# A change to a kernel

A Trainium2 kernel in Tile for eight cores. Each change is traced through the code before it is run; then its result is given, and at the end why.

## The inputs

From the reference program:

~~~python
kernel_name = 'mk_conv_preact_d1_conv_nchw768_fd60a1'
_drawn_inputs = setup_float32
def setup_float32(seed: int = 0):
    np.random.seed(seed)
    _w = jnp.asarray
    def _rec_inputs():
        import jax
        import jax.numpy as jnp
        _gk = jax.random.key(0)
        x = -0.0001538 + 1 * jax.random.normal(jax.random.fold_in(_gk, 1), (8, 768, 32, 32), jnp.float32)
        return x
    x = _rec_inputs()
    def _L0_conv_setup():
        import jax, jax.numpy as jnp
        import numpy as np
        N_HEADS = 12
        D_EMBED = 768
        D_HEAD = D_EMBED // N_HEADS
        key = jax.random.key(0)
        k1, k2, k3, k4, k5 = jax.random.split(key, 5)
        b, c, h, w = (8, D_EMBED, 32, 32)
        scale = 1.0 / np.sqrt(D_EMBED)
        return {'x': jax.random.normal(k1, (b, c, h, w), dtype=jnp.float32), 'in_proj_w': jax.random.normal(k2, (3 * D_EMBED, D_EMBED), dtype=jnp.float32) * scale, 'in_proj_b': jax.random.normal(k3, (3 * D_EMBED,), dtype=jnp.float32) * 0.02, 'out_proj_w': jax.random.normal(k4, (D_EMBED, D_EMBED), dtype=jnp.float32) * scale, 'out_proj_b': jax.random.normal(k5, (D_EMBED,), dtype=jnp.float32) * 0.02}
    _L0_conv_all = _L0_conv_setup()
    _L0_conv_in = {k: v for k, v in _L0_conv_all.items() if k in ('in_proj_w', 'in_proj_b', 'out_proj_w', 'out_proj_b', )}
    del _L0_conv_all
    return {
        "x": x,
        "L0_conv_in_proj_w": _L0_conv_in["in_proj_w"],
        "L0_conv_in_proj_b": _L0_conv_in["in_proj_b"],
        "L0_conv_out_proj_w": _L0_conv_in["out_proj_w"],
        "L0_conv_out_proj_b": _L0_conv_in["out_proj_b"],
    }
def setup_float32(seed=0):
    import zlib
    import numpy as np
    out = dict(_drawn_inputs(seed))
    spreads = {}
    factors = {'L0_conv_in_proj_b': 2.841, 'L0_conv_out_proj_b': 2.783}
    for name, (base, spread) in spreads.items():
        noise = np.random.default_rng([zlib.crc32(name.encode()), seed]).standard_normal(out[name].shape)
        drawn = base * np.exp(spread * noise) if base else spread * noise
        out[name] = jnp.asarray(drawn.astype(out[name].dtype))
    for name, factor in factors.items():
        out[name] = (out[name] * factor).astype(out[name].dtype)
    return out
def setup_inputs():
    return {k: jnp.asarray(v).astype(jnp.bfloat16) for k, v in setup_float32(0).items()}
~~~

## The kernel

This version passes the check below.

~~~python
from collections import deque
import concourse.bass as bass
from concourse import mybir
from concourse.libnrt import (
    PhysicalAddress,
    get_dma_mask_from_physical,
    logical_to_physical_core_id,
)
from concourse.masks import make_identity
F32 = mybir.dt.float32
BF16 = mybir.dt.bfloat16
AF = mybir.ActivationFunctionType
ALU = mybir.AluOpType
ET = mybir.EngineType
AX = mybir.AxisListType
NB, C, S = 8, 768, 1024
NCT = 6
NH, HD = 12, 64
NHP = 6
NKT = 8
QC = 256
NQC = S // QC
NU = 4
RING = 6
EPS = 1e-5
GC = C // 32
SAFE = 2.0**60
SQ_J = (2, 4, 5)
DVE_J = (0, 1, 3)
NWARM = (16, 2, 8)
ORDER = """k0 q00 k1 q10 k2 q20 v00 v10 v20 v30 k3 q30 k4 q40 k5 q50 v01 v11 v21 v31 q01 q11 q21 q31 q41 q51"""
WREADY = (0.0, 3.0, 10.0, 17.0)
FLIPS = {}
def input_shard_spec():
    return {}
def kernel(tc, ins, outs):
    nc = tc.nc
    x_d = ins["x"]
    w_in = ins["L0_conv_in_proj_w"]
    b_in = ins["L0_conv_in_proj_b"]
    w_out = ins["L0_conv_out_proj_w"]
    b_out = ins["L0_conv_out_proj_b"]
    out = outs[0]
    const = tc.sbuf_pool(name="const", bufs=1)
    with (
        const as const,
        tc.sbuf_pool(name="pring", bufs=RING) as pring,
        tc.sbuf_pool(name="work", bufs=2) as work,
        tc.tile_pool(name="recvd", bufs=1, space=bass.MemoryType.DRAM) as dpool,
        tc.psum_pool(name="psum", bufs=4) as psum,
    ):
        xt = const.tile([128, NCT, S], BF16, name="xt")
        xn = const.tile([128, NCT, S], BF16, name="xn")
        wt = const.tile([128, NCT, 3 * C], BF16, name="wt")
        wot = const.tile([128, NHP, NCT, 128], BF16, name="wot")
        kt = const.tile([128, NHP, S], BF16, name="kt")
        raw = const.tile([128, 14, C], BF16, name="raw")
        flag_r = const.tile([128, 7, 2 + QC], BF16, name="flag_r")
        qt = const.tile([128, NHP, S], BF16, name="qt")
        va = const.tile([128, NKT, NH, HD + 1], BF16, name="va")
        ident = const.tile([128, 128], BF16, name="ident")
        member = const.tile([32, C], BF16, name="member")
        same = const.tile([128, NCT, 3, 128], F32, name="same")
        bias_b = const.tile([24, 128], BF16, name="bias_b")
        bias = const.tile([128, 24], F32, name="bias")
        stats = const.tile([128, NCT, 2, 6], F32, name="stats")
        pst = const.tile([128, NCT, 2], F32, name="pst")
        gst = const.tile([128, NCT, 2], F32, name="gst")
        gsb = const.tile([128, NCT], F32, name="gsb")
        rstd = const.tile([128, NCT], F32, name="rstd")
        mhalf = const.tile([128, NCT], F32, name="mhalf")
        nbias = const.tile([128, NCT], F32, name="nbias")
        junk = const.tile([128, 512], BF16, name="junk")
        nc.vector.memset(junk[:], 1.0)
        nc.vector.memset(mhalf[:], -0.5)
        rall = const.tile([128, NQC * NHP, 4], F32, name="rall")
        pid = nc.scalar.partition_id()
        x_v = x_d.rearrange("b (j p) h w -> b p j (h w)", p=128)
        for j in range(NCT):
            nc.scalar.dma_start(out=xt[:, j, :], in_=x_v[bass.ds(pid, 1), :, j, :].rearrange("b p s -> (b p) s"))
        for o0 in (C, 0, 2 * C):
            for j in range(NCT):
                nc.sync.dma_start_transpose(out=wt[:, j, o0 : o0 + C], in_=w_in[o0 : o0 + C, j * 128 : (j + 1) * 128])
        for hp in range(NHP):
            nc.sync.dma_start_transpose(out=wot[:, hp, :, :].rearrange("p j o -> p (j o)"),
                                        in_=w_out[:, hp * 128 : (hp + 1) * 128])
        nc.gpsimd.dma_start(out=bias_b[0:18, :], in_=b_in.rearrange("(t p) -> t p", p=128))
        nc.gpsimd.dma_start(out=bias_b[18:24, :], in_=b_out.rearrange("(t p) -> t p", p=128))
        nc.gpsimd.memset(member[:], 1.0)
        nc.gpsimd.affine_select(out=member[:], in_=member[:], pattern=[[1, C]], compare_op=ALU.is_ge,
                                fill=0.0, base=0, channel_multiplier=-GC)
        nc.gpsimd.affine_select(out=member[:], in_=member[:], pattern=[[-1, C]], compare_op=ALU.is_ge,
                                fill=0.0, base=GC - 1, channel_multiplier=GC)
        make_identity(nc, ident[:])
        nc.gpsimd.memset(va[:, :, :, HD : HD + 1], 1.0)
        rows = (slice(0, 64), slice(64, 128))
        sync = mybir.DependencyInfo(mybir.DependencyClass.Sync, mybir.DependencyReason.DATA)
        def mm2(ks, a, lhsT, rhs, first, last):
            yield from passes(((0, ks), (1, ks)), a, lhsT, rhs, lambda p, k: p == 0 and first(k),
                              lambda p, k: p == 1 and last(k))
        def passes(seq, a, lhsT, rhs, first, last):
            fin = []
            was = None
            for p, ks in seq:
                if was is not None:
                    yield
                if was not in (None, p):
                    n = nc.tensor.nop()
                    for m in fin:
                        tc.add_manual_dep(n.ins, m.ins.name, sync, reason="row tiles swap banks")
                was = p
                for k in ks:
                    fin = []
                    for r in range(2):
                        b = r ^ p
                        fin.append(nc.tensor.matmul(a(k, b), lhsT=lhsT(k, r, b), rhs=rhs(k, r, b),
                                                    start=first(p, k), stop=last(p, k)))
        def mm6(a, n, lhsT, rhs):
            yield from mm2(range(NCT), lambda k, b: a[:, b, 0:n], lhsT, rhs, lambda k: k == 0, lambda k: k == NCT - 1)
        turns = [0]
        def turn():
            turns[0] += 1
            return {"tag": f"ps{turns[0] % 4}", "bufs": 1}
        def acc_tile():
            return psum.tile([128, 2, 512], F32, name="acc", **turn())
        def acc_tile_b():
            return psum.tile([128, 2, 1024], BF16, name="accb", **turn())
        def channel_stats(j):
            for h in range(2):
                nc.vector.bn_stats(stats[:, j, h, :], xt[:, j, h * 512 : (h + 1) * 512])
            nc.vector.bn_aggr(pst[:, j, :], stats[:, j, :, :].rearrange("p a b -> p (a b)"))
            nc.vector.scalar_tensor_tensor(pst[:, j, 1:2], pst[:, j, 0:1], pst[:, j, 0:1], pst[:, j, 1:2], ALU.mult, ALU.add)
        def group_stats(g, j):
            for i in range(max(j - 1, 0), min(j + 2, NCT)):
                nc.tensor.matmul(g[:, i, :], lhsT=same[:, j, i - j + 1, :], rhs=pst[:, j, :],
                                 start=j == 0 and i == 0, stop=j == NCT - 1 and i == NCT - 1)
        def group_scales(g):
            nc.vector.tensor_copy(gst[:], g[:])
            nc.vector.scalar_tensor_tensor(gsb[:], gst[:, :, 0], -1.0, gst[:, :, 0], ALU.mult, ALU.mult)
            nc.vector.scalar_tensor_tensor(gsb[:], gst[:, :, 1], EPS, gsb[:], ALU.add, ALU.add)
            nc.gpsimd.tensor_tensor(rstd[:], gsb[:], mhalf[:], ALU.pow)
            nc.vector.scalar_tensor_tensor(nbias[:], gst[:, :, 0], -1.0, rstd[:], ALU.mult, ALU.mult)
        def proj_k(hp):
            a = acc_tile()
            yield from mm6(a, 512,
                lambda j, r, b: wt[rows[r], j, C + hp * 128 : C + (hp + 1) * 128],
                lambda j, r, b: xn[rows[r], j, b * 512 : (b + 1) * 512])
            nc.vector.tensor_scalar(kt[:, hp, :], a[:].rearrange("p b s -> p (b s)"), bias[:, 6 + hp : 7 + hp], None, ALU.add)
        def proj_q(hp, half):
            a = acc_tile()
            s0 = half * 512
            yield from mm6(a, QC,
                lambda j, r, b: wt[rows[r], j, hp * 128 : (hp + 1) * 128],
                lambda j, r, b: xn[rows[r], j, s0 + b * QC : s0 + (b + 1) * QC])
            nc.vector.tensor_scalar(qt[:, hp, s0 : s0 + 512].rearrange("p (b s) -> p b s", b=2), a[:, :, 0:QC],
                                    bias[:, hp : hp + 1], None, ALU.add)
        def proj_v(st, half):
            a = acc_tile()
            o0 = 2 * C + half * 384
            yield from mm6(a, 384,
                lambda j, r, b: xn[rows[r], j, (st + b) * 128 : (st + b + 1) * 128],
                lambda j, r, b: wt[rows[r], j, o0 : o0 + 384])
            nc.vector.tensor_copy(va[:, st : st + 2, half * 6 : half * 6 + 6, 0:HD],
                                  a[:, :, 0:384].rearrange("p b (h d) -> p b h d", d=HD))
        ptiles = {}
        def score_unit(step, u):
            c, hp = step
            if u == 0:
                ptiles[step] = pring.tile([128, NU, 2, 2 * QC], BF16, name="pt", tag="pt")
            s = psum.tile([128, 2, 512], F32, name="sc", **turn())
            for k in range(2):
                for h in range(2):
                    nc.tensor.matmul(
                        s[:, h, k * QC : (k + 1) * QC],
                        lhsT=kt[rows[h], hp, (2 * u + k) * 128 : (2 * u + k + 1) * 128],
                        rhs=qt[rows[h], hp, c * QC : (c + 1) * QC], start=True, stop=True)
            nc.scalar.activation(ptiles[step][:, u, :, :], s[:, :, :], AF.Exp, scale=0.125)
        o_t = {}
        def av(step):
            c, hp = step
            if c not in o_t:
                o_t[c] = work.tile([128, 2, C], BF16, name="o_t", tag="o_t", bufs=NQC)
            p = ptiles.pop(step)
            a = acc_tile()
            early = NKT - 2 if step == (NQC - 1, NHP - 1) else NKT
            k1 = [(h, k) for h in range(2) for k in range(early)]
            k2 = [(h, k) for h in range(2) for k in range(early, NKT)]
            seq = ((0, k1), (1, k1), (1, k2), (0, k2)) if k2 else ((0, k1), (1, k1))
            yield from passes(seq,
                lambda i, b: a[:, b, i[0] * 65 : (i[0] + 1) * 65],
                lambda i, r, b: p[rows[r], i[1] // 2, i[0], (i[1] % 2) * QC + b * 128 : (i[1] % 2) * QC + (b + 1) * 128],
                lambda i, r, b: va[rows[r], i[1], 2 * hp + i[0], :],
                lambda q, i: q == 0 and i == (0, 0), lambda q, i: q == seq[-1][0] and i == seq[-1][1][-1])
            av4 = a[:, :, 0:130].rearrange("p q (h d) -> p q h d", d=65)
            rr = rall[:, c * NHP + hp, :].rearrange("p (q h) -> p q h", q=2)
            nc.vector.reciprocal(rr, av4[:, :, :, 64])
            if c == 0 and not coll:
                nc.vector.tensor_copy(gate[:], rall[:, c * NHP + hp, 0:1])
                open_collective(0)
            nc.vector.tensor_tensor(
                o_t[c][:, :, hp * 128 : (hp + 1) * 128].rearrange("p q (h d) -> p q h d", d=HD),
                av4[:, :, :, 0:64], rr.unsqueeze(3).to_broadcast([128, 2, 2, 64]), ALU.mult)
        ot_t = {}
        ot_last = []
        def otrans(c, hps):
            if c not in ot_t:
                ot_t[c] = work.tile([128, NHP, QC], BF16, name="ot_t", tag="ot_t")
            a = acc_tile_b()
            for k, hp in enumerate(hps):
                for q in range(2):
                    for r in range(2):
                        col = (k * 2 + q) * 64
                        nc.tensor.transpose(
                            a[:, r, col : col + 64], o_t[c][rows[r], q, hp * 128 : (hp + 1) * 128], ident[rows[r], rows[r]])
            for k, hp in enumerate(hps):
                ot_last[:] = [nc.vector.tensor_scalar(
                    ot_t[c][:, hp, :].rearrange("p (q r s) -> p r q s", q=2, r=2),
                    a[:, :, k * 128 : (k + 1) * 128].rearrange("p r (q s) -> p r q s", q=2),
                    bias[:, 12 + hp : 13 + hp], None, ALU.add)]
        y_t = {}
        def new_y(c):
            y_t[c] = work.tile([128, 2 + NCT * QC], BF16, name="y_t", tag="y_t")
        order = []
        def after(a, b):
            tc.add_manual_dep(a.ins, b.ins.name, sync, reason="order on the engine")
        def outproj(c, jp):
            if jp == 0:
                new_y(c)
            a = acc_tile()
            yield from mm6(a, QC,
                lambda hp, r, b: wot[rows[r], hp, 2 * jp + b, :],
                lambda hp, r, b: ot_t[c][rows[r], hp, :])
            emit_y(c, jp, a)
        def last_av(hold):
            c = NQC - 1
            new_y(c)
            hold[:] = [acc_tile()]
            part = outproj_part(c, hold[0], ((0, range(3)), (0, range(3, NHP - 1)), (1, range(NHP - 1))))
            g = av((c, NHP - 1))
            for k in (g, g, g, part, g):
                next(k, None)
            hold.append(part)
        def last_otrans(hps, hold):
            c = NQC - 1
            next(hold[1])
            otrans(c, hps)
            next(hold[1], None)
            make_flags(ot_last[0])
        def outproj_late(c, hold):
            yield from outproj_part(c, hold[0], ((1, (NHP - 1,)), (0, (NHP - 1,))))
            flagged = order[-1]
            emit_y(c, 0, hold[0])
            after(order[1], flagged)
        def outproj_part(c, a, seq):
            yield from passes(seq, lambda hp, b: a[:, b, 0:QC],
                lambda hp, r, b: wot[rows[r], hp, b, :],
                lambda hp, r, b: ot_t[c][rows[r], hp, :],
                lambda p, hp: p == 0 and hp == 0, lambda p, hp: p == 0 and hp == NHP - 1)
        def emit_y(c, jp, a):
            for b in range(2):
                j = 2 * jp + b
                order.append(nc.vector.scalar_tensor_tensor(
                    y_t[c][:, 2 + j * QC : 2 + (j + 1) * QC], a[:, b, 0:QC], bias[:, 18 + j : 19 + j],
                    xt[:, j, c * QC : (c + 1) * QC], ALU.add, ALU.add))
        out_v = out.rearrange("b (j p) h w -> b p j (h w)", p=128)
        recv_d = dpool.tile([128, 7, NCT * QC], BF16, name="recv_d")
        raw_r = raw[:].rearrange("p (r a) c -> p r (a c)", r=7)
        wt_r = wt[:].rearrange("p j o -> p (j o)")[:, 0 : 7 * NCT * QC].rearrange("p (r a) -> p r a", r=7)
        recvs = [recv_d[:], raw_r, raw_r, wt_r]
        flag2 = const.tile([128, 2], F32, name="flag2")
        flags = const.tile([128, 16], F32, name="flags")
        flag_i = const.tile([1, 1], mybir.dt.int32, name="flag_i")
        ones = const.tile([128, 1], F32, name="ones")
        gate = const.tile([128, 1], F32, name="gate")
        nc.gpsimd.memset(flags[:], 0.0)
        nc.gpsimd.memset(ones[:], 1.0)
        coll = []
        def open_collective(c):
            last = c == NQC - 1
            cm = tc.collective(replica_groups=[list(range(8))], shared_outs=[recvs[c]] + [flag_r[:]] * last + [gate[:]] * (c == 0),
                               sems=NCT if last else 3, alternate_barrier_sems=True)
            coll[:] = [cm, cm.__enter__()]
        def close_collective():
            coll[0].__exit__(None, None, None)
        def to_root(sem, src, dst, store):
            cc = coll[1]
            for arm in tc.SwitchCoreId([ET.Pool, ET.SP], n=256):
                rank = arm.logical % 8
                root_l = arm.logical - rank
                def phys(lg):
                    return logical_to_physical_core_id(lg, arm.node_id_4, trn_type="TRN2")
                if rank:
                    pa = PhysicalAddress.from_phys(phys(root_l), node_id=arm.node_id_4)
                    mask = get_dma_mask_from_physical(arm.pa.phys, pa.phys)
                    cc.remote_dma(dst[:, rank - 1, :], src, remote_sem=sem,
                                  pid=pa.pnc, routing_id=pa.rid, dma_engine_mask=mask)
                else:
                    n = sum(
                        bin(get_dma_mask_from_physical(phys(root_l + r), arm.pa.phys)).count("1")
                        for r in range(1, 8)
                    )
                    cc.wait_entry_barrier(synchronizes=[dst])
                    cc.wait_inc(sem, n, acquire=[dst])
                    store()
        def gather(c, si, j0, nj):
            y = y_t[c]
            first = c == NQC - 1 and j0 == 0
            dst = flag_r[:] if first else recvs[c][:, :, j0 * QC : (j0 + nj) * QC]
            src = y[:, 2 + j0 * QC - 2 * first : 2 + (j0 + nj) * QC]
            def store():
                ov = out_v[:, :, j0 : j0 + nj, c * QC : (c + 1) * QC]
                nc.sync.dma_start(out=ov[0], in_=y[:, 2 + j0 * QC : 2 + (j0 + nj) * QC].rearrange("p (j s) -> p j s", j=nj))
                for j in range(nj):
                    nc.sync.dma_start(out=ov[1:8, :, j, :].rearrange("r p s -> p r s"),
                                      in_=dst[:, :, 2 * first + j * QC : 2 * first + (j + 1) * QC])
                if first:
                    nc.gpsimd.tensor_copy(flags[:, 0:14].rearrange("p (r t) -> p r t", r=7), dst[:, :, 0:2])
                    nc.gpsimd.tensor_copy(flags[:, 14:16], y[:, 0:2])
            to_root(coll[1].sems[si], src, dst, store)
        def make_flags(behind):
            r = rall[:].rearrange("p a b -> p (a b)")
            f = y_t[NQC - 1]
            for k, (op, cmp, bound) in enumerate(((ALU.max, ALU.is_gt, SAFE), (ALU.min, ALU.is_lt, 1.0 / SAFE))):
                after(nc.vector.tensor_reduce(flag2[:, k : k + 1], r, AX.X, op), behind)
                order[:] = [nc.vector.tensor_scalar(f[:, k : k + 1], flag2[:, k : k + 1], bound, None, cmp)]
        def exact():
            for sec in range(3):
                nc.sync.dma_start(out=raw[:, 0:NCT, :], in_=w_in[sec * C : (sec + 1) * C, :].rearrange("(t p) c -> p t c", p=128))
                for t in range(NCT):
                    a = psum.tile([128, NCT, 128], BF16, name="xa", **turn())
                    for j in range(NCT):
                        nc.tensor.transpose(a[:, j, :], raw[:, t, j * 128 : (j + 1) * 128], ident[:])
                    nc.vector.tensor_copy(wt[:, :, sec * C + t * 128 : sec * C + (t + 1) * 128], a[:])
            with tc.For_i(0, NB, 1) as b:
                nc.sync.dma_start(out=xt[:], in_=x_v[bass.ds(b, 1)].rearrange("b p j s -> (b p) j s"))
                g = psum.tile([128, NCT, 2], F32, name="xg", **turn())
                for j in range(NCT):
                    channel_stats(j)
                    group_stats(g, j)
                group_scales(g)
                for j in range(NCT):
                    nc.vector.tensor_scalar(xn[:, j, :], xt[:, j, :], rstd[:, j : j + 1], nbias[:, j : j + 1], ALU.mult, ALU.add)
                for hp in range(NHP):
                    for dst, o0, bi in ((qt, 0, 0), (kt, C, 6)):
                        a = acc_tile()
                        for h in range(2):
                            for j in range(NCT):
                                nc.tensor.matmul(a[:, h, :], lhsT=wt[:, j, o0 + hp * 128 : o0 + (hp + 1) * 128],
                                                 rhs=xn[:, j, h * 512 : (h + 1) * 512], start=j == 0, stop=j == NCT - 1)
                        nc.vector.tensor_scalar(dst[:, hp, :], a[:].rearrange("p b s -> p (b s)"),
                                                bias[:, bi + hp : bi + hp + 1], None, ALU.add)
                for t in range(NKT):
                    a = acc_tile()
                    for h in range(2):
                        for j in range(NCT):
                            nc.tensor.matmul(a[:, h, 0:384], lhsT=xn[:, j, t * 128 : (t + 1) * 128],
                                             rhs=wt[:, j, 2 * C + h * 384 : 2 * C + (h + 1) * 384],
                                             start=j == 0, stop=j == NCT - 1)
                    nc.vector.tensor_copy(va[:, t, :, 0:HD].rearrange("p (a h) d -> p a h d", a=2),
                                          a[:, :, 0:384].rearrange("p a (h d) -> p a h d", d=HD))
                for c in range(NQC):
                    o = work.tile([128, 2, C], BF16, name="xo", tag="o_t", bufs=NQC)
                    for q in range(2):
                        for hd in range(NH):
                            hp, rw = hd // 2, rows[hd % 2]
                            s = acc_tile()
                            s0 = c * QC + q * 128
                            for h in range(2):
                                nc.tensor.matmul(s[:, h, :], lhsT=qt[rw, hp, s0 : s0 + 128],
                                                 rhs=kt[rw, hp, h * 512 : (h + 1) * 512], start=True, stop=True)
                            m = work.tile([128, 4], F32, name="xm", tag="xm")
                            nc.vector.tensor_reduce(m[:, 0:1], s[:].rearrange("p a b -> p (a b)"), AX.X, ALU.max)
                            nc.vector.tensor_scalar(m[:, 1:2], m[:, 0:1], -0.125, None, ALU.mult)
                            p = pring.tile([128, 2, S], BF16, name="xp", tag="pt")
                            nc.scalar.activation(p[:, 0, :], s[:].rearrange("p a b -> p (a b)"), AF.Exp,
                                                 scale=0.125, bias=m[:, 1:2], accum_out=m[:, 2:3])
                            nc.vector.reciprocal(m[:, 3:4], m[:, 2:3])
                            a = psum.tile([128, NKT, 128], BF16, name="xpt", **turn())
                            for k in range(NKT):
                                nc.tensor.transpose(a[:, k, :], p[:, 0, k * 128 : (k + 1) * 128], ident[:])
                            nc.vector.tensor_copy(p[:, 1, :], a[:].rearrange("p k q -> p (k q)"))
                            u = psum.tile([128, HD], F32, name="xu", **turn())
                            for k in range(NKT):
                                nc.tensor.matmul(u[:], lhsT=p[:, 1, k * 128 : (k + 1) * 128], rhs=va[:, k, hd, 0:HD],
                                                 start=k == 0, stop=k == NKT - 1)
                            nc.vector.tensor_scalar(o[:, q, hd * HD : (hd + 1) * HD], u[:], m[:, 3:4], None, ALU.mult)
                    ot = work.tile([128, NHP, QC], BF16, name="xot", tag="ot_t")
                    for hp in range(NHP):
                        a = psum.tile([128, QC], BF16, name="xoa", **turn())
                        for q in range(2):
                            nc.tensor.transpose(a[:, q * 128 : (q + 1) * 128], o[:, q, hp * 128 : (hp + 1) * 128], ident[:])
                        nc.vector.tensor_scalar(ot[:, hp, :], a[:], bias[:, 12 + hp : 13 + hp], None, ALU.add)
                    y = work.tile([128, NCT, QC], BF16, name="xy", tag="y_t")
                    for j in range(NCT):
                        a = psum.tile([128, QC], F32, name="xya", **turn())
                        for hp in range(NHP):
                            nc.tensor.matmul(a[:], lhsT=wot[:, hp, j, :], rhs=ot[:, hp, :],
                                             start=hp == 0, stop=hp == NHP - 1)
                        nc.vector.scalar_tensor_tensor(y[:, j, :], a[:], bias[:, 18 + j : 19 + j],
                                                       xt[:, j, c * QC : (c + 1) * QC], ALU.add, ALU.add)
                    nc.sync.dma_start(out=out_v[bass.ds(b, 1), :, :, c * QC : (c + 1) * QC].rearrange("b p j s -> (b p) j s"),
                                      in_=y[:])
        def plan():
            P = 0.263
            static = []
            ready = {}
            def add(key, deps, cost, dve, fn, *a):
                static.append((key, deps, cost, dve, lambda: fn(*a)))
            def add_k(hp):
                add(("k", hp), [("wk", 0)], 12 * P, 1.2, proj_k, hp)
            def add_q(hp, c):
                add(("q", hp, c), [("wq", 0)], 6 * P, 0.65, proj_q, hp, c)
            def add_v(st, half):
                add(("v", st, half), [("wv", 0)], 9 * P, 0.9, proj_v, st, half)
            ready.update({("wk", 0): WREADY[0], ("wq", 0): WREADY[1], ("wv", 0): WREADY[2], ("wo", 0): WREADY[3]})
            for w in ORDER.split():
                n = [int(d) for d in w if d.isdigit()]
                if w[0] == "k":
                    add_k(*n)
                elif w[0] == "q":
                    add_q(*n)
                elif w[0] == "v":
                    add_v(2 * n[0], n[1])
            steps = [(c, hp) for c in range(NQC) for hp in range(NHP)]
            units = deque()
            cand = []
            avq = []
            post = deque()
            t = 0.0
            dve_free = 0.0
            act = [0.0]
            ps = [0.0] * 4
            nps = 0
            AHEAD = 1
            av_done = 0
            decision = 0
            extra = 0
            av_left = {c: set(range(NHP)) for c in range(NQC)}
            issued_steps = 0
            ACT = 0.92
            BLOCK, BLOCK_US, QUEUE = 256, 3.65, 35
            LAT = 0.25
            def unit_at(s, u):
                c, hp = s
                if u == 0 and issued_steps - av_done >= RING:
                    return None
                r = [ready.get(("q", hp, c // 2)), ready.get(("k", hp))]
                return None if None in r else max(r + [ps[nps % 4], act[0] - AHEAD])
            def deps_at(deps, slot=True):
                r = [ready.get(d) for d in deps]
                return None if None in r else max(r + [ps[nps % 4]] * slot)
            hist = deque([(0, -4.0), (14, 0.0)], maxlen=40)
            block = -0.35
            def pe(cost, n):
                nonlocal t, block
                i0 = hist[-1][0]
                edge = -(-(i0 + 1) // BLOCK) * BLOCK
                if edge <= i0 + n:
                    frac = (edge - i0) / n
                    at = t + frac * cost
                    seq = at
                    for (a, ta), (b, tb) in zip(hist, list(hist)[1:] + [(edge, at)]):
                        if a <= edge - QUEUE <= b:
                            seq = ta + (tb - ta) * (edge - QUEUE - a) / max(b - a, 1)
                    block = max(seq, block + BLOCK_US)
                    t += max(0.0, block + 0.05 - at)
                t += cost
                hist.append((i0 + n, t))
            def size(key):
                if key in (("av", NQC - 1, NHP - 1), ("ot", NQC - 1, 2)):
                    return 140 if key[0] == "av" else 36
                return {"av": 128, "ot": 24, "wv": 24}.get(key[0] if isinstance(key, tuple) else key, 48)
            def issue_unit():
                nonlocal issued_steps, nps
                s, u = units.popleft()
                if u == 0:
                    issued_steps += 1
                score_unit(s, u)
                pe(P, 8)
                act[0] = max(act[0], t + LAT) + ACT
                ps[nps % 4] = act[0] + LAT
                nps += 1
                if u == NU - 1:
                    avq.append((act[0] + LAT, s))
            def next_unit():
                nonlocal extra
                if not units:
                    for s in steps:
                        if s[0] and ("k", NHP - 1) not in ready and extra >= 7:
                            break
                        if s[0] == NQC - 1 and steps[0][0] < s[0]:
                            break
                        r = unit_at(s, 0)
                        if r is not None and r <= max(t, ps[nps % 4], act[0] - AHEAD):
                            units.extend((s, u) for u in range(NU))
                            steps.remove(s)
                            extra += s[0] > 0
                            break
                        if r is not None:
                            cand.append(r)
                return unit_at(*units[0]) if units else None
            def start(item):
                nonlocal nps
                key, cost, dve, fn = item
                g = fn()
                if key == "late":
                    slot = hold_slot.pop()
                else:
                    slot = nps % 4
                    ps[slot] = 1e9
                    nps += 1
                if key == ("av", NQC - 1, NHP - 1):
                    hold_slot.append(slot)
                    slot = nps % 4
                    ps[slot] = 1e9
                    nps += 1
                if key == "late":
                    finish((item, slot, g))
                    return None
                if g is None:
                    pe(cost, size(key))
                    done(item, slot)
                    return None
                next(g)
                pe(cost / 2, size(key) / 2)
                return item, slot, g
            def done(item, slot):
                nonlocal dve_free
                dve_free = max(dve_free, t + LAT) + item[2]
                ps[slot] = dve_free + LAT
                key = item[0]
                if isinstance(key, tuple):
                    ready[key] = (dve_free - item[2] + 0.33 if key[0] == "ot" else dve_free) + LAT
                if isinstance(key, tuple) and key[0] == "av":
                    c, hp = key[1:]
                    av_left[c].remove(hp)
                    if c == NQC - 1:
                        post_last(hp)
                    elif not av_left[c] & set(range(hp // 3 * 3, hp // 3 * 3 + 3)):
                        post_half(c, hp // 3, not av_left[c])
            def finish(run):
                item, slot, g = run
                for _ in g:
                    pass
                pe(item[1] / 2, size(item[0]) / 2 + 1)
                done(item, slot)
            hold = []
            hold_slot = []
            def post_half(c, half, last):
                post.append(([("av", c, 3 * half + i) for i in range(3)] + [("y", c - 2, 2)] * (c > 1), ("ot", c, half), 0.3, 1.0,
                             lambda: otrans(c, range(3 * half, 3 * half + 3))))
                if last:
                    for jp in range(3):
                        def f(jp=jp):
                            yield from outproj(c, jp)
                            gather(c, jp, 2 * jp, 2)
                            if jp == 2:
                                close_collective()
                                open_collective(c + 1)
                        post.append(([("ot", c, 0), ("ot", c, 1), ("wo", 0)],
                                     ("y", c, jp), 6 * P, 0.7, f))
            def post_last(hp):
                c = NQC - 1
                for part, hps in enumerate(((0, 1, 2), (3, 4), (5,))):
                    if hp in hps and not av_left[c] & set(hps):
                        late = part == 2
                        post.append(([("y", c - 2, 2)] + [("av", c, h) for h in hps] + [("ot", c, 1)] * late,
                                     ("ot", c, part), 0.1 * len(hps) + 3.5 * P * late, 0.33 * len(hps),
                                     lambda hps=hps: last_otrans(hps, hold) if 5 in hps else otrans(c, hps)))
                if hp == NHP - 1:
                    for jp in range(3):
                        def f(jp=jp):
                            yield from outproj(c, jp) if jp else outproj_late(c, hold)
                            for i in range(2):
                                gather(c, 2 * jp + i, 2 * jp + i, 1)
                        post.append(([("ot", c, 2)], ("y", c, jp) if jp else "late", 6 * P if jp else P, 0.8, f))
            def choose(r):
                nonlocal av_done
                nonlocal decision
                found = []
                for i, it in enumerate(post):
                    r0 = deps_at(it[0], it[1] != "late")
                    if r0 is not None and r0 <= t:
                        found.append(("post", i))
                    elif r0 is not None:
                        cand.append(r0)
                    if it[1] == "late":
                        break
                hungry = r is None and act[0] - t < 2.0 and issued_steps - av_done < RING
                for kind in ("static", "av") if hungry else ("av", "static"):
                    if kind == "static":
                        for i, it in enumerate(static[:10]):
                            r = deps_at(it[1])
                            if r is not None and r <= t:
                                found.append((kind, i))
                            elif r is not None:
                                cand.append(r)
                        continue
                    for i, (at, s) in enumerate(avq):
                        final = s == (NQC - 1, NHP - 1)
                        r = deps_at([("ot", NQC - 1, 0)] if final else
                                    [("v", st, s[1] // 3) for st in range(0, NKT, 2)])
                        if r is not None:
                            r = max(r, at - 0.85 * final)
                            if r <= t:
                                found.append((kind, i))
                            else:
                                cand.append(r)
                if not found:
                    return None
                decision += 1
                pick = FLIPS.get(decision, 0)
                if pick == 9 and cand:
                    return None
                kind, i = found[pick % len(found)]
                if kind == "post":
                    it = post[i]
                    del post[i]
                    return it[1:]
                if kind == "static":
                    it = static.pop(i)
                    return (it[0],) + it[2:]
                s = avq.pop(i)[1]
                av_done += 1
                if s == (NQC - 1, NHP - 1):
                    return ("av",) + s, 1.07 + 1.5 * P, 0.45, lambda: last_av(hold)
                return ("av",) + s, 1.07, 0.45, lambda: av(s)
            def unit_now():
                r = next_unit()
                if r is not None and r <= t:
                    issue_unit()
                    return True, r
                if r is not None:
                    cand.append(r)
                return False, r
            open_runs = deque()
            while steps or units or avq or post or static or open_runs:
                cand.clear()
                did, r = unit_now()
                if did:
                    while unit_now()[0]:
                        pass
                    if open_runs:
                        finish(open_runs.popleft())
                    continue
                item = choose(r) if len(open_runs) < 2 else None
                if item is not None:
                    prev = open_runs.popleft() if open_runs else None
                    run = start(item)
                    if run is not None:
                        open_runs.append(run)
                    if prev is not None:
                        finish(prev)
                    continue
                if open_runs:
                    t += 0.25
                    finish(open_runs.popleft())
                    continue
                t = max(t + 0.01, min(cand))
            print("planned", t, act[0], dve_free)
        with tc.manual_schedule(engines={ET.PE}):
            warm = psum.tile([128, 2, 512], F32, name="warm", **turn())
            def keep_warm(n):
                for i in range(n):
                    for r in range(2):
                        nc.tensor.matmul(warm[:, r, :], lhsT=junk[rows[r], 0:128], rhs=junk[rows[r], :],
                                         start=True, stop=True)
            nc.gpsimd.memset(same[:, 0, 0, :], 0.0)
            nc.gpsimd.memset(same[:, NCT - 1, 2, :], 0.0)
            for jj in range(0, NCT, 2):
                a = acc_tile()
                for b in range(2):
                    lo, hi = max(jj + b - 1, 0), min(jj + b + 2, NCT)
                    d = lo - (jj + b - 1)
                    nc.tensor.matmul(a[:, b, d * 128 : (d + hi - lo) * 128], lhsT=member[:, (jj + b) * 128 : (jj + b + 1) * 128],
                                     rhs=member[:, lo * 128 : hi * 128], start=True, stop=True)
                    nc.vector.tensor_scalar(same[:, jj + b, d : d + hi - lo, :].rearrange("p d c -> p (d c)"),
                                            a[:, b, d * 128 : (d + hi - lo) * 128], 1.0 / GC, None, ALU.mult)
            b_ps = psum.tile([128, 24], BF16, name="b_ps", **turn())
            nc.tensor.transpose(b_ps[:], bias_b[:], ident[0:24, 0:24])
            nc.vector.tensor_copy(bias[:], b_ps[:])
            keep_warm(NWARM[0])
            for j in SQ_J:
                nc.scalar.activation(kt[:, j, :], xt[:, j, :], AF.Square, scale=(1.0 / S) ** 0.5, accum_out=pst[:, j, 1:2])
            g_ps = psum.tile([128, NCT, 2], F32, name="g_ps", **turn())
            for j in range(NCT):
                if j in DVE_J:
                    channel_stats(j)
                else:
                    nc.vector.tensor_scalar(xn[:, j, :], xt[:, j, :], 1.0 / S, None, ALU.mult, ALU.add, accum_out=pst[:, j, 0:1])
                group_stats(g_ps, j)
                keep_warm(NWARM[1 if j < NCT - 1 else 2])
            group_scales(g_ps)
            for j in range(NCT):
                if j in (2, 5):
                    nc.scalar.activation(xn[:, j, :], xt[:, j, :], AF.Identity, scale=rstd[:, j : j + 1], bias=nbias[:, j : j + 1])
                else:
                    nc.vector.tensor_scalar(xn[:, j, :], xt[:, j, :], rstd[:, j : j + 1], nbias[:, j : j + 1], ALU.mult, ALU.add)
            plan()
            close_collective()
        after(nc.vector.tensor_reduce(flag2[:, 0:1], flags[:], AX.X, ALU.max), order[-1])
        f_ps = psum.tile([1, 1], F32, name="f_ps", **turn())
        nc.tensor.matmul(f_ps[:], lhsT=flag2[:, 0:1], rhs=ones[:], start=True, stop=True)
        nc.vector.tensor_scalar(flag_i[:], f_ps[:], 0.0, None, ALU.is_gt)
        unsafe = nc.values_load(flag_i[0:1, 0:1], min_val=0, max_val=1)
        with tc.If(unsafe > 0):
            exact()
~~~

## The check

Each version is built for the chip and then run in the instruction-level simulator with its race detector on. The run must end, and the outputs must be finite and agree with the reference within bounds. A version can fail by a data race, a semaphore race, a deadlock, NaN or inf, wrong values, a read of memory that it has not written, or a refusal by the build. The simulator fills memory that was never written with NaN and refuses most reads of bytes that still belong to an earlier tile. Tile gives a tile its slot at its first write; tiles of one tag take their slots in the order in which the code first writes them, while other ready work may be reordered; a deadlock over slots is found when the kernel is built.

## Change 1, to the kernel above

~~~diff
--- before.py
+++ after.py
@@ -27,9 +27,8 @@
 SAFE = 2.0**60
 SQ_J = (2, 4, 5)
 DVE_J = (0, 1, 3)
-NWARM = (16, 2, 8)
+NWARM = (10, 3, 8)
 ORDER = """k0 q00 k1 q10 k2 q20 v00 v10 v20 v30 k3 q30 k4 q40 k5 q50 v01 v11 v21 v31 q01 q11 q21 q31 q41 q51"""
-WREADY = (0.0, 3.0, 10.0, 17.0)
 FLIPS = {}
 def input_shard_spec():
     return {}
@@ -74,10 +73,11 @@
         nc.vector.memset(junk[:], 1.0)
         nc.vector.memset(mhalf[:], -0.5)
         rall = const.tile([128, NQC * NHP, 4], F32, name="rall")
-        pid = nc.scalar.partition_id()
+        pids = nc.sync.partition_id(), nc.scalar.partition_id()
         x_v = x_d.rearrange("b (j p) h w -> b p j (h w)", p=128)
         for j in range(NCT):
-            nc.scalar.dma_start(out=xt[:, j, :], in_=x_v[bass.ds(pid, 1), :, j, :].rearrange("b p s -> (b p) s"))
+            eng, pid = (nc.sync, nc.scalar)[j % 2], pids[j % 2]
+            eng.dma_start(out=xt[:, j, :], in_=x_v[bass.ds(pid, 1), :, j, :].rearrange("b p s -> (b p) s"))
         for o0 in (C, 0, 2 * C):
             for j in range(NCT):
                 nc.sync.dma_start_transpose(out=wt[:, j, o0 : o0 + C], in_=w_in[o0 : o0 + C, j * 128 : (j + 1) * 128])
@@ -402,6 +402,7 @@
                                       in_=y[:])
         def plan():
             P = 0.263
+            WREADY = (0.0, 3.0, 10.0, 19.0)
             static = []
             ready = {}
             def add(key, deps, cost, dve, fn, *a):
@@ -665,21 +666,25 @@
                     for r in range(2):
                         nc.tensor.matmul(warm[:, r, :], lhsT=junk[rows[r], 0:128], rhs=junk[rows[r], :],
                                          start=True, stop=True)
-            nc.gpsimd.memset(same[:, 0, 0, :], 0.0)
-            nc.gpsimd.memset(same[:, NCT - 1, 2, :], 0.0)
+            keep_warm(NWARM[0])
+            zero = const.tile([32, 128], BF16, name="zero")
+            nc.vector.memset(zero[:], 0.0)
             for jj in range(0, NCT, 2):
                 a = acc_tile()
                 for b in range(2):
                     lo, hi = max(jj + b - 1, 0), min(jj + b + 2, NCT)
                     d = lo - (jj + b - 1)
+                    if hi - lo < 3:
+                        e = 0 if d else 2
+                        nc.tensor.matmul(a[:, b, e * 128 : (e + 1) * 128], lhsT=member[:, (jj + b) * 128 : (jj + b + 1) * 128],
+                                         rhs=zero[:], start=True, stop=True)
                     nc.tensor.matmul(a[:, b, d * 128 : (d + hi - lo) * 128], lhsT=member[:, (jj + b) * 128 : (jj + b + 1) * 128],
                                      rhs=member[:, lo * 128 : hi * 128], start=True, stop=True)
-                    nc.vector.tensor_scalar(same[:, jj + b, d : d + hi - lo, :].rearrange("p d c -> p (d c)"),
-                                            a[:, b, d * 128 : (d + hi - lo) * 128], 1.0 / GC, None, ALU.mult)
+                nc.scalar.mul(same[:, jj : jj + 2, :, :].rearrange("p b d c -> p b (d c)"), a[:, :, 0:384], 1.0 / GC)
             b_ps = psum.tile([128, 24], BF16, name="b_ps", **turn())
             nc.tensor.transpose(b_ps[:], bias_b[:], ident[0:24, 0:24])
             nc.vector.tensor_copy(bias[:], b_ps[:])
-            keep_warm(NWARM[0])
+            keep_warm(NWARM[1])
             for j in SQ_J:
                 nc.scalar.activation(kt[:, j, :], xt[:, j, :], AF.Square, scale=(1.0 / S) ** 0.5, accum_out=pst[:, j, 1:2])
             g_ps = psum.tile([128, NCT, 2], F32, name="g_ps", **turn())
~~~

### Trace

1. The diff in order.
 - `NWARM` goes from (16, 2, 8) to (10, 3, 8), and the module-level `WREADY` goes away.
 - `pid` becomes the pair `pids` on sync and scalar. The six loads of `xt[:, j, :]` alternate between those queues, j = 0, 2, 4 on sync and 1, 3, 5 on scalar.
 - `WREADY` becomes a local of `plan()`, its last value 19.0.
 - The two gpsimd memsets of `same` go. `keep_warm(NWARM[0])` moves ahead of the `member` products. A new `const` tile `zero` [32, 128] BF16 appears, with a vector memset. One extra matmul fills the missing 128-column block of `a` at j = 0 and j = 5. One `nc.scalar.mul` per pair replaces two vector `tensor_scalar`s.
 - The call after the `bias` copy becomes `keep_warm(NWARM[1])`. PSUM tiles touched: `warm`, three `acc` and `b_ps`, all tagged through `turn()`.

2. `WREADY`: who reads it? Only `ready.update({("wk", 0): WREADY[0], ...})`, inside `plan()` and after the assignment. The name is bound. The value 19.0 moves only the planner's estimate of when `outproj` becomes ready, so it alters issue order and no operand.

3. `xt` loads: each j writes its own 1024 columns, and the batch index comes from a partition id read on the same engine that issues the DMA. `pids[j % 2]` pairs with `(nc.sync, nc.scalar)[j % 2]`, so no register crosses engines. The sync queue now has three plain loads ahead of the transposes. Could a transpose be disturbed by them? The Trainium skill's page on DMA says that a transpose next to ordinary DMAs needs nothing; only a second transposing stream corrupts. All transposes still come from sync. Closed.

4. Space for `zero`: 256 bytes per partition. Const before the change:
 - `xt`, `xn`, `kt`, `qt`: 4 × 12288 = 49152; `wt` 27648; `wot` 9216; `raw` 21504; `flag_r` 3612; `va` 12480. Running total 123612.
 - `ident` 256, `member` 1536, `same` 9216, `bias_b` 256, `bias` 96, `stats` 288, `pst` and `gst` 96, four [128, 6] tiles 96, `junk` 1024, `rall` 384, small flags 84. Total 136944.
 - `pt` 6 × 8192 = 49152; `o_t` 4 × 3072 = 12288; `ot_t` 6144; `y_t` 6152; `xm` 32. Total 210712.
 Rounding small tiles up to 32 bytes adds about 264, giving 210976; with `zero` it is 211232. Usable space is about 208 KiB, so about 1,600 bytes remain.

5. The extra matmul. At j = 0: lo = 0, hi = 2, d = 1, so e = 0 and columns 0:128 get `member.T @ zero`; the real product takes 128:384. At j = 5: lo = 4, hi = 6, d = 0, so e = 2, columns 256:384; the real product takes 0:256. A middle trip, j = 2, has hi - lo = 3 and skips the branch. Both operands lie on partitions 0 to 31, K = 32, both BF16. Does the second `start=True` in the same bank hurt the first block? `first_mm` clears bits and not data, and nothing accumulates later, so the zeros stay readable.

6. `nc.scalar.mul`: source [128, 2, 384] F32 in PSUM over two banks, destination `same[:, jj:jj+2]` as [128, 2, 384] F32 in SBUF. Columns 0:384 of both banks are written on every trip, jj = 0, 2, 4. The scalar engine may read PSUM, and 768 elements stay under its 4K. With the memsets gone, these writes cover all of `same` with the same values. `zero` is written by its memset before its matmul in traced order, so the dependency is tracked.

7. `keep_warm` moved: what does that do to the slot of `warm`? Tags count from `turns = [0]`, and nothing calls `turn()` before the manual block, since the earlier uses are inside functions not yet called. By hand:
 - `warm`: turns 1, `ps1`.
 - `a` at jj = 0, 2, 4: turns 2, 3, 4, so `ps2`, `ps3`, `ps0`.
 - `b_ps`: turns 5, `ps1`.
 - `g_ps`: turns 6, `ps2`.
 Each tag has `"bufs": 1`. So `warm` and `b_ps` share one slot of `ps1`. All four tags hold 2 × 512 × 4 = 4096 bytes, two banks each, eight banks in all; no spare slot exists.

8. Before the change, the first write of `warm` was `keep_warm(NWARM[0])`, placed after `nc.tensor.transpose(b_ps[:], ...)` and `tensor_copy(bias[:], b_ps[:])`. A slot is given at first write, so `b_ps` took `ps1`, was freed after the copy, and `warm` took it next, keeping it to the last `keep_warm` in the j loop. The next user of `ps1` is turn 9, inside `plan()`, after that.

9. After the change, the order of tensor-engine instructions is:
 - `keep_warm(10)`: 20 matmuls, the first of which gives `ps1` to `warm`.
 - the `member` products into `ps2`, `ps3`, `ps0`.
 - `transpose(b_ps[:], ...)`, which needs `ps1`.
 - `keep_warm(NWARM[1])`, 6 more matmuls into the same `warm` tile.
 - in the j loop, `keep_warm(3)` five times and `keep_warm(8)` at j = 5, all into `warm`.
 `warm` is one tile, created once, and its release depends on all of its accessors, the last being the j = 5 matmuls.

10. Can the scheduler escape by running the later `warm` matmuls before the transpose? The block is `tc.manual_schedule(engines={ET.PE})`, whose name and use here say that the tensor engine keeps the written order. The data forbids it as well: the j-loop matmuls could move only by leaving that order, and slots of one tag go in first-write order, `warm` then `b_ps`. The transpose waits for the release of `warm`; that release waits for matmuls queued behind the transpose on the same engine. The cycle closes on every schedule.

11. Weighing. Steps 2 to 6 find no fault; the nearest was the space total, with about 1,600 bytes left. Step 9 gives a certain cycle over the single slot of `ps1`, met while slots are being assigned, before any value could be computed. The forecast is a deadlock over slots found when the kernel is built: `b_ps` waits for `warm`, and `warm` cannot end before `b_ps` has been written.

Verdict before the run: it deadlocks (chance of passing: 4 in 100).

### Result

The version deadlocked.

~~~text
concourse.bass_interp.DeadlockException: Deadlock detected!
Tile b_ps_224 (needed by I-225, InstMatmult from kernel.py::685) is waiting for a slot of tag 'ps1' of pool 'psum' (bufs=1); all of that tag's slots are held by warm_187.
If the tiles on a line above must be live at the same time, raise bufs= for their tag or give some of them another tag.
Core 0, ins I-226, InstTensorCopy from kernel.py::686 deadlocked waiting for instruction I-225, InstMatmult from kernel.py::685 to complete in instruction I-226
Core 0, ins I-227, InstMatmult from kernel.py::667 deadlocked waiting for instruction I-225, InstMatmult from kernel.py::685 to start in instruction I-227
Core 0, ins I-228, InstMatmult from kernel.py::667 deadlocked waiting for instruction I-227, InstMatmult from kernel.py::667 to start in instruction I-228
Core 0, ins I-229, InstMatmult from kernel.py::667 deadlocked waiting for instruction I-227, InstMatmult from kernel.py::667 to start in instruction I-229
Core 0, ins I-232, InstMatmult from kernel.py::667 deadlocked waiting for instruction I-230, InstMatmult from kernels/tile
~~~

## Trying a fix

Steps 7 to 10 found this fault: warm_187 holds the only `ps1` slot (bufs=1) that b_ps_224 needs at I-225, line 685, while I-227, line 667, queues behind it. The repair must end the first tile before the transpose; a fresh turn for the later warming keeps the moved call.

~~~diff
--- before.py
+++ after.py
@@ -685,4 +685,5 @@
             nc.tensor.transpose(b_ps[:], bias_b[:], ident[0:24, 0:24])
             nc.vector.tensor_copy(bias[:], b_ps[:])
+            warm = psum.tile([128, 2, 512], F32, name="warm", **turn())
             keep_warm(NWARM[1])
             for j in SQ_J:
~~~

`keep_warm` reads `warm` when called, so its first tile ends after 20 matmuls and `b_ps` can take `ps1`. The new tile takes turn 6, `ps2`, freed by the first `nc.scalar.mul`; `g_ps` takes `ps3`, freed by the second. The planned part starts at turn 7 and reaches `ps2` only at turn 10, behind all warming matmuls. The space total stays as it was. The remaining risk is the issue order shifted by 19.0, which the deadlock hid. Chance of passing: 88 in 100.

The patched version passed the check.

The run confirms that ending the first `warm` before the transpose cures the deadlock for the check; the patched version was not run on a chip. The change is kept whole. No slot is given up, since the plan still finds two tags free of `warm` and `g_ps`; but the second warm burst now waits for the first `nc.scalar.mul`, and `g_ps` for the second. "The repair must end the first tile before the transpose" is too strict: a turn skipped before `b_ps` would put it on `ps2` and also break the cycle. "The planned part starts at turn 7" is false: `g_ps` takes turn 7, the plan starts at 8. Reaching `ps2` at turn 10 is right.

## Why change 1 failed

By the check's text a tile takes its slot at its first write, and Tile releases it only after all of the tile's accesses. Before the change `keep_warm(NWARM[0])` was written after the `bias` copy, so `b_ps` took the shared slot and freed it before the first write of `warm`. That order of writing protected the pair; a slot of its own did not. After the change `warm` is written first and holds the slot until matmuls that queue behind the transpose into `b_ps`, and the transpose waits for that slot.

On a chip. The build stops while the instructions are being ordered, so no program exists and nothing reaches a chip.

The trace in hindsight. Steps 7 to 9 decided it, and the patched version bears them out by separating only the two warm bursts. Step 10 has a loose ground, "The data forbids it as well": the `warm` matmuls read only `junk` and write only `warm`, so no data ties them to `b_ps`; the written order of the tensor engine holds them. That order was read from the name `manual_schedule`, an inference which the message bears out. The space sum in step 4 recounts to 211232 of about 212,800. The patched version keeps `zero`, the split `xt` loads and the added matmuls, which settles those doubts for the check.

To carry over. When a warm-up or other long-lived PSUM tile is written earlier under rotating one-slot tags, count the tags again. Make sure no tile of the same tag is first written between its new first write and its last use on an engine held to written order.
